# A change to a kernel

A Trainium2 kernel in raw Bass. Each change is traced through the code before it is run; then its result is given, and at the end why.

## The inputs

From the reference program:

~~~python
kernel_name = 'mk_decoder_postln_d1_seqx_r2_e0f250'
~~~

The reference program's inputs, by name, type and shape:

~~~text
x: float32 [8, 512, 512]
ctx_1024: float32 [8, 512, 512]
L0_attn_decay_logit: float32 [512]
L0_attn_W: float32 [512, 512]
L0_attn_b: float32 [512]
L0_attn_conv_w: float32 [512, 1, 5]
L0_attn_conv_b: float32 [512]
L0_xattn_igate_w: float32 [8, 1536]
L0_xattn_igate_b: float32 [8]
L0_xattn_fgate_w: float32 [8, 1536]
L0_xattn_fgate_b: float32 [8]
L0_xattn_ln_scale: float32 [512]
L0_ffn_r1_w: float32 [256, 518]
L0_ffn_r1_b: float32 [256]
L0_ffn_r2_w: float32 [32, 256]
L0_ffn_w_up: float32 [32, 2048, 512]
L0_ffn_w_down: float32 [32, 512, 1024]
L0_ffn_a_up: float32 [16, 256, 512]
L0_ffn_a_down: float32 [16, 512, 128]
~~~

## The kernel

This version passes the check below. Parts that the changes do not touch are left out, as marked.

~~~python
from contextlib import ExitStack
import concourse.bass as bass
from concourse import mybir
F32 = mybir.dt.float32
BF16 = mybir.dt.bfloat16
I32 = mybir.dt.int32
U32 = mybir.dt.uint32
ALU = mybir.AluOpType
ACT = mybir.ActivationFunctionType
AX = mybir.AxisListType
P = 128
NB, T, D = 8, 512, 512
C = D // P
TB = T // P
NT = NB * TB
TAPS, PAD = 5, 2
NH, DH = 8, 64
NE, NG = 32, 16
RH = D // 2
# ... lines 20 to 22 left out
CAP = int(1.25 * NB * T / NE)
CAP2 = CAP - P
NTOK = NB * T
NSTAT = 6
GATE = 40
GROW = 72
NP = NH // 2
VW = DH + 1
PVN = 96
SW = NP * VW
INT = T - P
MASKED = -1e30
R_AT = TB * GROW
# ... lines 36 to 39 left out
        self.t, self.off, self.slot = t, off, off % 2
# ... lines 41 to 58 left out
    def at(self, name, b):
        per = len(self.names)
        return self.sem, b.line(per, self.lead * per + self.index[name] + 1)
# ... lines 62 to 65 left out
    def __init__(self, arena, size, used=0):
        self.arena, self.size, self.used = arena, size, used
    def take(self, *shape, dt=F32):
        n = 1
        for s in shape:
            n *= s
        words = n if dt != BF16 else (n + 1) // 2
        at, self.used = self.used, self.used + words + words % 2
        assert self.used <= self.size, (self.used, self.size)
        v = self.arena[:, at:at + words]
        if dt != F32:
            v = v.bitcast(dt)
        if len(shape) == 2:
            v = v.rearrange("p (a b) -> p a b", a=shape[0])
        if len(shape) == 3:
            v = v.rearrange("p (a b c) -> p a b c", a=shape[0], b=shape[1])
        return v
# ... lines 83 to 94 left out
def decoder_kernel(nc, xT_d, kT_d, v_d, decay_d, WT_d, b_d, cw_d, cb_d, wi_d, wf_d, ib_d, fb_d, ln_d,
# ... lines 96 to 99 left out
    with ctx:
# ... lines 101 to 103 left out
        def steps(name, names, lead=3):
            p = Steps(sem(name), names, lead)
            every[name.split("_")[-1]].append(p)
            return p
# ... lines 108 to 114 left out
        arena = ctx.enter_context(nc.sbuf_tensor("arena", [P, ROOM], F32))
# ... lines 116 to 123 left out
        posh = keep.take(TB)
        sc_all = keep.take(NT // 4, 4 * NE)
        w_all = keep.take(NT, 2)
        e_all = keep.take(NT, 2)
        tid_l = keep.take(2 * NE)
        w_l = keep.take(2 * NE)
        idx_l = keep.take(2 * NE, dt=I32)
        iota_e = keep.take(NE)
        idx_g = [keep.take(2, dt=I32) for _ in range(2)]
# ... lines 133 to 140 stand in the diff
        cw = room.take(C, TAPS)
        cb = room.take(C)
        rb = room.take(C)
        lns = room.take(D)
        r1x = room.take(C, RH)
        r1s = room.take(RH)
# ... lines 147 to 153 stand in the diff
        xT = room.take(C, T + 2 * PAD)
        ST = room.take(C, T)
        cv = room.take(C, T)
        x1 = [room.take(TB, D) for _ in range(2)]
        qT = [room.take(C, T) for _ in range(2)]
        kT = [room.take(C, T) for _ in range(2)]
        qs = [room.take(INT) for _ in range(2)]
        va = [room.take(TB, NH * VW + PVN - VW) for _ in range(2)]
        Dm = [room.take(2 * T) for _ in range(2)]
        vw = room.take(TB - 1, NH, VW)
        St = room.take(TB - 1, NP, VW)
        x2 = [room.take(TB, D) for _ in range(2)]
# ... lines 166 to 179 stand in the diff
        en = [room.take(TB, NH) for _ in range(2)]
        wcol = room.take(TB, NH)
        bn1 = room.take(TB, 6)
        mv1 = room.take(TB, 2)
        rs1 = room.take(TB)
        nb1 = room.take(TB)
        den = room.take(2, TB)
        nz = room.take(TB)
        bn2 = room.take(TB, 6)
# ... lines 189 to 199 left out
        junk = zeros.bitcast(BF16).rearrange("p (a d) -> p a d", a=TB)
        zeros = zeros[:, 0:D]
# ... lines 202 to 211 left out
        Tb = bank[2]
        Bb = bank[3]
        Sp, Pp = two
        ld_first = sem("ld_first_consts")
        ld_c = sem("ld_consts")
        ld_x = sem("ld_x")
        ld_k = [sem(f"ld_k{i}") for i in range(2)]
        ld_v = [sem(f"ld_v{i}") for i in range(2)]
        st_x2 = [sem(f"st_x2_{i}") for i in range(2)]
        st_acc = [sem(f"st_acc{i}") for i in range(2)]
        st_dum = sem("st_dummy_rows")
# ... lines 223 to 229 stand in the diff
        re_t = steps("ret_tensor", [f"w{tb}" for tb in range(TB)])
        n1_a = steps("ln1_scalar", [f"raw{tb}" for tb in range(TB)] + [f"out{tb}" for tb in range(TB)])
        n1_v = steps("ln1_vector", [f"bn{tb}" for tb in range(TB)] + ["aggr"])
# ... lines 233 to 241 stand in the diff
        at_t = steps("att_tensor", [f"s{j}" for j in range(NP)])
        pv_t = steps("pv_tensor", [f"pv{j}" for j in range(NP)])
        at_a = steps("att_scalar", [f"exp{h}" for h in range(NH)])
        at_v = steps("att_vector", [f"mul{j}" for j in range(NP)])
        qs_v = steps("qscale_vector", [f"qs{j}" for j in range(NP)])
        st_t = steps("state_tensor", ["r"] + [f"p{q}" for q in range(TB - 1)])
        st_a = steps("state_scalar", ["S0"])
        st_v = steps("state_vector", ["vw", "m1", "S1", "m2", "S2"])
        ev_v = steps("ev_vector", [x for j in range(NP) for x in (f"neg{j}", f"den{j}", f"eps{j}", f"rec{j}", f"out{j}")])
# ... lines 251 to 254 left out
        ro_a = steps("router_scalar", [f"x{tb}" for tb in range(TB)] + ["st", "h0", "h1", "lg", "exp"])
# ... lines 256 to 259 left out
        b0 = Batch(0, 0)
        bl = Batch(0, NB - 1)
        xc = xT[:, :, PAD:PAD + T]
        room2 = Room(arena, ROOM)
        wu = [room2.take(C, 2 * INTER) for _ in range(2)]
        wd = [room2.take(J, D) for _ in range(2)]
        au = [room2.take(C, 2 * AINT) for _ in range(2)]
        ad = [room2.take(D) for _ in range(2)]
# ... lines 268 to 286 left out
        slot = room2.take(2, NT)
# ... lines 288 to 294 left out
        Lh = [room2.take(LG, P) for _ in range(2)]
        Hh = [room2.take(LG, 2, 2 * NE) for _ in range(2)]
        room3 = Room(arena, ROOM, late)
        xg = [room3.take(2, D) for _ in range(2)]
        xeT = room3.take(C, CAP)
        sg = [room3.take(CAP) for _ in range(2)]
        hact = room3.take(J + 1, CAP)
        yT = room3.take(C, CAP)
        yy = [room3.take(2, D) for _ in range(2)]
        room4 = Room(arena, ROOM)
        fin = [room4.take(TB, D) for _ in range(NB)]
        ln_st = [room4.take(TB, 6) for _ in range(2)]
        ln_mv = [room4.take(TB, 2) for _ in range(2)]
        ln_rs = [room4.take(TB) for _ in range(2)]
# ... lines 309 to 319 left out
        se_v = steps("sel_vector", ["scT0", "scT1", "thr", "upper"] +
                     [x for i in range(NSEL) for x in (f"cmp{i}", f"bit{i}", f"thr{i}")] +
                     ["gt", "need", "off", "eqthr", "eq", "eqscan", "eqoff", "eqok", "eqsel", "sel", "scan",
                      "selbase", "masked", "posT0", "posT1", "oh0", "pr0", "s0", "oh1", "pr1", "s1",
                      "hi", "lo_", "hi2"], 0)
# ... lines 325 to 331 left out
        up_t = steps("up_tensor", [f"up{j}" for j in range(J + 1)], 2)
# ... lines 333 to 350 left out
        def _(sp):
            for done in st_x2 + st_acc:
                sp.sem_inc(done, 16)
            def load_x(b):
                sp.wait_ge(*re_v.at(f"tap{TAPS - 2}_{C - 1}", b - 1))
                sp.dma_start(xc, xT_d[b.line(1)]).then_inc(ld_x, 16)
            def load_context(b):
                sp.wait_ge(*pv_t.at(f"pv{NP - 1}", b - 2))
                sp.dma_start(kT[b.slot], kT_d[b.line(1)]).then_inc(ld_k[b.slot], 16)
                for tb in range(TB):
                    dst = va[b.slot][:, tb, 0:NH * VW].rearrange("p (h w) -> p h w", h=NH)[:, :, 0:DH]
# ... lines 362 to 368 left out
                if a:
                    load_context(n)
                if r:
                    store_x2(n - 2)
                if x2:
                    load_x(n + 2)
            for dst, src in ((a_dec, decay_d), (cw, cw_d), (cb, cb_d), (rb, b_d)):
                sp.dma_start(dst, src).then_inc(ld_first, 16)
            load_x(b0)
# ... lines 378 to 385 stand in the diff
            for rows in (x2_d, acc_d):
                sp.dma_start(rows[NTOK:NTOK + P], zeros).then_inc(st_dum, 16)
                sp.dma_start(rows[NTOK + P:], zeros[0:CAP2]).then_inc(st_dum, 16)
            load_x(b0 + 1)
            sp.wait_ge(*cs_v.at("misc", b0))
            run_pipeline(step)
            sp.wait_ge(*ro_v.at("save", bl))
            sp.wait_ge(*ro_t.at("lg", bl))
            for done in st_x2 + st_acc:
                sp.wait_ge(done, 16 * NB // 2 + 16)
            def load_expert(e, pair):
                s = e.slot
                sp.wait_ge(*up_t.at(f"up{J - 1}", e - 2))
                sp.dma_start(wu[s], wup_d[e.line(1)]).then_inc(ld_wu[s], 16)
                sp.wait_ge(*up_t.at(f"up{J}", e - 2))
# ... lines 401 to 419 left out
        def _(pe):
            start(pe, "tensor")
            pe.wait_ge(ld_c, 16 * NCONST)
            pe.wait_ge(*cs_p.at("iota", b0))
            pe.wait_ge(*cs_v.at("gkv", b0))
            def broadcast_max(b, h):
                if h == 0:
                    pe.wait_ge(*ga_v.at("lo", b))
                    pe.wait_ge(*ga_a.at("mid", b))
                    pe.wait_ge(*qs_v.at(f"qs{NP - 1}", b - 1))
                elif h % 2 or h == 2:
                    pe.wait_ge(*at_a.at(f"exp{h - 1}", b))
                else:
                    pe.wait_ge(*qs_v.at(f"qs{h // 2 - 2}", b))
                pe.matmul(Bb[:, :], identh, upper_h.rearrange("p a t -> p (a t)"), start=True, stop=False)
                pe.matmul(Bb[:, :], sel[:, h, :], bfs[b.slot], start=False, stop=True).then_inc(bc_t(f"bc{h}"), 1)
            def broadcast_decay(b, j):
                if j < NP - 1:
# ... lines 438 to 444 stand in the diff
                w = Wb[tb % 2]
                if tb == 0:
                    pe.wait_ge(*st_a.at("S0", b - 1))
                elif tb == 1:
                    pe.wait_ge(*st_v.at("S1", b - 1))
                else:
                    pe.wait_ge(*n1_a.at(f"raw{tb - 2}", b))
                rows = slice(tb * P, (tb + 1) * P)
                for c in range(C):
# ... lines 454 to 459 left out
                    w = Wb[tb % 2]
                    pe.wait_ge(*n1_a.at(f"out{tb}", b))
                    if tb >= 2:
                        pe.wait_ge(*qt_a.at(f"q{tb - 2}", b))
                    for c in range(C):
                        m = pe.transpose(w[:, c * P:(c + 1) * P], x1[b.slot][:, tb, c * P:(c + 1) * P], ident)
                    m.then_inc(qt_t(f"t{tb}"), 1)
            def gates_k(b, chunks):
                if chunks[0] == 0:
# ... lines 469 to 483 stand in the diff
                pe.wait_ge(*ro_a.at("st", b - 2))
                for tb in range(TB):
                    m = pe.transpose(Tb[:, tb * GROW:(tb + 1) * GROW], gm[0:GROW, tb * P:(tb + 1) * P],
                                     ident[0:GROW, 0:GROW])
# ... lines 488 to 496 stand in the diff
                    if q == 0:
                        pe.wait_ge(*ro_a.at("lg", b - 2))
                    dst = (Wb[0], Wb[1], Tb)[q]
                    for h in range(NH):
                        half = slice(h % 2 * DH, h % 2 * DH + DH)
                        m = pe.matmul(dst[half, h // 2 * VW:(h // 2 + 1) * VW], va[b.slot][:, q, h * VW:h * VW + DH],
                                      vw[:, q, h, :], start=True, stop=True)
                    m.then_inc(st_t(f"p{q}"), 1)
            def scores(b, j):
                if j:
                    pe.wait_ge(*at_v.at(f"mul{j - 1}", b))
                else:
                    pe.wait_ge(*at_v.at(f"mul{NP - 1}", b - 1))
                for tb in range(TB):
                    rows = slice(tb * P, (tb + 1) * P)
                    for r in range(2):
                        half = slice(r * DH, (r + 1) * DH)
                        m = pe.matmul(Sp[:, r * T + tb * P:r * T + (tb + 1) * P], kT[b.slot][half, j, rows],
                                      qT[b.slot][half, j, rows], start=True, stop=True)
                m.then_inc(at_t(f"s{j}"), 1)
            def values(b, j):
# ... lines 518 to 522 left out
                else:
                    pe.wait_ge(*ev_v.at(f"out{NP - 1}", b - 1))
                for r in range(2):
                    h = 2 * j + r
                    for tb in range(TB):
                        pe.matmul(Pp[:, r * T + tb * PVN:r * T + (tb + 1) * PVN],
                                  Dm[j % 2][:, r * T + tb * P:r * T + (tb + 1) * P],
# ... lines 530 to 534 left out
                for q in range(TB - 1):
                    for r in range(2):
                        half = slice(r * DH, (r + 1) * DH)
                        at = r * T + (q + 1) * PVN
# ... lines 539 to 556 left out
            def router_stats(b, before):
                pe.wait_ge(*ro_v.at("stats", b))
                pe.wait_ge(*ro_p.at("l2", b))
                if before:
                    pe.wait_ge(*ga_a.at("relu", b + 2))
# ... lines 562 to 564 left out
                for tb in range(TB):
                    m = pe.transpose(Tb[0:NSTAT, tb * P:(tb + 1) * P], st6[:, tb, :], ident)
# ... lines 567 to 571 left out
            def router_hidden_stats(b):
                pe.wait_ge(*ro_a.at("st", b))
                for k in range(RM):
                    pe.matmul(Wb[k][:, :], r1s[:, k * P:(k + 1) * P], stT, start=False, stop=True)\
                        .then_inc(ro_t(f"h{k}"), 1)
            def router_logits(b):
                pe.wait_ge(*ro_a.at("h1", b))
                for tb in range(TB):
                    for k in range(RM):
                        m = pe.matmul(Wb[0][:, tb * NE:(tb + 1) * NE], hg[:, k, tb * P:(tb + 1) * P],
                                      r2[:, k, :], start=(k == 0), stop=(k == RM - 1))
                m.then_inc(ro_t("lg"), 1)
            def step(n, a, s, r, x1, x2):
# ... lines 585 to 608 left out
                if a:
                    queries(n, (0, 1))
                    gates_k(n, (0, 1))
                    queries(n, (2, 3))
                    gates_k(n, (2, 3))
                if s:
                    broadcast_max(n - 1, 6)
                if r:
                    router_in(n - 2, a, (0, 1))
                if a:
                    gates_q(n, (0, 1))
                if r:
                    router_in(n - 2, a, (2, 3))
                if s:
                    broadcast_max(n - 1, 7)
                if a:
                    gates_q(n, (2, 3))
# ... lines 626 to 631 stand in the diff
                    router_hidden(n - 2, 0)
                    router_hidden(n - 2, 1)
                    router_hidden_stats(n - 2)
                if s:
                    broadcast_decay(n - 1, 3)
                if a:
                    gate_columns(n)
                if r:
                    router_logits(n - 2)
                if s:
# ... lines 642 to 654 left out
            for i in range(NSEL):
                pe.wait_ge(*se_v.at(f"cmp{i}", b0))
                pe.matmul(Tb[:, 0:1], blk, cnt, start=True, stop=True).then_inc(se_t(f"cnt{i}"), 1)
            last = slice(P - 1, P)
            for name, w, after, col in (("gtc", blk, "gt", cnt), ("eqo", low, "eqscan", cmpb[:, NT // 4 - 1, last]),
                                        ("selo", low, "scan", pos[:, NT // 4 - 1, last])):
                pe.wait_ge(*se_v.at(after, b0))
                pe.matmul(Tb[:, 0:1], w, col, start=True, stop=True).then_inc(se_t(name), 1)
# ... lines 663 to 667 left out
            for i in range(2 * NT // LG):
                pe.wait_ge(*li_v.at(f"t{i}", b0))
                for j in range(LG):
                    m = pe.matmul(Tb[:, 0:4 * NE], Lh[i % 2][:, j], Hh[i % 2][:, j].rearrange("p a b -> p (a b)"),
# ... lines 672 to 683 left out
            def up(e, j):
# ... lines 685 to 699 left out
                m.then_inc(up_t(f"up{j}"), 1)
# ... lines 701 to 722 left out
            def expert(e, first, last_):
                up(e, 0)
                if not first:
                    rows_out(e - 1)
                for j in range(1, J + 1):
                    up(e, j)
# ... lines 729 to 735 left out
        def _(act):
            start(act, "scalar")
            act.wait_ge(ld_first, 64)
            act.activation(a_dec, a_dec, ACT.Exp, scale=-1.0).then_inc(cs_a("dec"), 1)
            act.wait_ge(*cs_v.at("tap", b0))
            def inputs(b, c):
# ... lines 742 to 744 left out
                act.activation(ST[:, c, :], xc[:, c, :], ACT.Identity, scale=a_one[:, c:c + 1])\
                    .then_inc(re_a(f"u{c}"), 1)
                act.activation(cv[:, c, :], xc[:, c, :], ACT.Identity, scale=cw[:, c, PAD:PAD + 1],
                               bias=cb[:, c:c + 1]).then_inc(re_a(f"cv{c}"), 1)
            def raw_rows(b, tb):
# ... lines 750 to 752 left out
                act.activation(raw[:, tb, :], Wb[tb % 2][:, :], ACT.Copy).then_inc(n1_a(f"raw{tb}"), 1)
            def norm1_out(b):
                act.wait_ge(*n1_p.at("shift", b))
                act.wait_ge(*l2_v.at("sum", b - 2))
                for tb in range(TB):
                    act.activation(x1[b.slot][:, tb, :], raw[:, tb, :], ACT.Identity, scale=rs1[:, tb:tb + 1],
                                   bias=nb1[:, tb:tb + 1]).then_inc(n1_a(f"out{tb}"), 1)
            def norm3_out(b):
                act.wait_ge(*l2_p.at("shift3", b))
                act.wait_ge(*ro_v.at("stats", b - 1))
                for tb in range(TB):
                    act.activation(x2[b.slot][:, tb, :], x2[b.slot][:, tb, :], ACT.Identity, scale=rs3[:, tb:tb + 1],
# ... lines 765 to 768 left out
                act.wait_ge(*ro_t.at("lg", b - 1))
                for tb in range(TB):
                    m = act.activation(junk2[:, tb, :], x2[b.slot][:, tb, :], ACT.Square,
                                       accum_out=rsq[:, tb:tb + 1])
                m.then_inc(n3_a("sq"), 1)
            def queries(b):
                act.wait_ge(*qs_v.at(f"qs{NP - 1}", b - 2))
                for tb in range(TB):
                    act.wait_ge(*qt_t.at(f"t{tb}", b))
# ... lines 778 to 783 stand in the diff
                act.activation(g_ig[0:NH], Tb[0:NH, :], ACT.Identity, bias=gbias[0:NH]).then_inc(ga_a("ig"), 1)
                act.activation(g_ab[0:NH], Tb[32:GATE, :], ACT.Abs, bias=gbias[32:GATE]).then_inc(ga_a("abs"), 1)
                act.activation(g_rl[0:NH], Tb[32:GATE, :], ACT.Relu, scale=-1.0, bias=nbias[32:GATE])\
                    .then_inc(ga_a("relu"), 1)
                act.wait_ge(*ga_a.at("abs", b))
                act.activation(g_ab[0:NH], g_ab[0:NH], ACT.Exp, scale=-1.0).then_inc(ga_a("exp"), 1)
                act.wait_ge(*ga_a.at("exp", b))
# ... lines 791 to 796 stand in the diff
                act.wait_ge(*ga_v.at("r1", b))
                act.activation(g_m0[0:NH], g_r[0:NH], ACT.Copy).then_inc(ga_a("m0"), 1)
                act.activation(bfs[b.slot][32:GATE], g_r[0:NH], ACT.Copy).then_inc(ga_a("mid"), 1)
# ... lines 800 to 807 stand in the diff
                act.wait_ge(*at_a.at(f"exp{NH - 1}", b - 2))
                act.wait_ge(*st_v.at("vw", b - 1))
                cols = Tb[:, 0:TB * GROW].rearrange("p (a g) -> p a g", a=TB)
                act.activation(gcol[b.slot], cols[:, :, 0:NH], ACT.Copy).then_inc(ga_a("gcol"), 1)
                act.activation(en[b.slot], cols[:, :, 32:32 + NH], ACT.Exp).then_inc(ga_a("en"), 1)
                act.activation(wcol, cols[:, :, 64:64 + NH], ACT.Exp).then_inc(ga_a("w"), 1)
            def decays(b, h):
                act.wait_ge(*bc_t.at(f"bc{h}", b))
                if h >= 4:
# ... lines 817 to 819 left out
                if h == 0:
                    act.wait_ge(*ga_a.at("gcol", b))
                d = Dm[h // 2 % 2][:, h % 2 * T:(h % 2 + 1) * T]
                for tb in range(TB):
                    m = act.activation(d[:, tb * P:(tb + 1) * P], Bb[:, tb * P:(tb + 1) * P], ACT.Exp,
                                       bias=gcol[b.slot][:, tb, h:h + 1])
                m.then_inc(at_a(f"exp{h}"), 1)
            def first_state(b):
                act.wait_ge(*st_t.at("p0", b))
                act.activation(St[:, 0].rearrange("p j w -> p (j w)"), Wb[0][:, 0:SW], ACT.Copy).then_inc(st_a("S0"), 1)
            def router_1(b, before):
# ... lines 831 to 833 left out
                for tb in range(TB):
                    act.wait_ge(*ro_t.at(f"x{tb}", b))
                    act.activation(x2T[:, :, tb * P:(tb + 1) * P],
                                   Wb[tb % 2][:, :].rearrange("p (c t) -> p c t", c=C), ACT.Copy)\
                        .then_inc(ro_a(f"x{tb}"), 1)
            def router_stats(b):
                act.wait_ge(*ro_t.at("st", b))
                act.activation(stT[0:NSTAT], Tb[0:NSTAT, :], ACT.Copy).then_inc(ro_a("st"), 1)
            def router_2(b, k):
                act.wait_ge(*ro_t.at("lg", b - 1))
                act.wait_ge(*ro_t.at(f"h{k}", b))
                act.activation(hg[:, k, :], Wb[k][:, :], ACT.Gelu, bias=r1b[:, k:k + 1]).then_inc(ro_a(f"h{k}"), 1)
            def router_3(b):
                act.wait_ge(*ro_t.at("lg", b))
                act.wait_ge(*ro_v.at("lsub", b - 1))
                act.activation(lg, Wb[0][:, 0:TB * NE].rearrange("p (a e) -> p a e", a=TB), ACT.Copy)\
                    .then_inc(ro_a("lg"), 1)
            def router_4(b):
                act.wait_ge(*ro_v.at("lsub", b))
                act.activation(pr, pr, ACT.Exp).then_inc(ro_a("exp"), 1)
            def step(n, a, s, r, x1, x2):
# ... lines 855 to 881 left out
                    queries(n)
                if s:
                    decays(n - 1, 6)
                if r:
                    router_1(n - 2, a)
                if x1:
                    inputs(n + 1, 2)
                if s:
                    decays(n - 1, 7)
# ... lines 891 to 896 stand in the diff
                if a:
                    gates_3(n)
                    gates_4(n)
                if r:
                    router_2(n - 2, 0)
                    router_2(n - 2, 1)
                if a:
                    gates_f(n)
                if r:
# ... lines 906 to 911 stand in the diff
                if r:
                    router_4(n - 2)
            for c in range(C):
                inputs(b0, c)
            act.wait_ge(ld_c, 16 * NCONST)
            run_pipeline(step)
            def rows_in(e):
                act.wait_ge(*up_t.at(f"up{J}", e - 1))
                for k in range(2):
                    act.wait_ge(*xr_t.at(f"x{k}", e))
                    act.activation(xeT[:, 2 * k:2 * k + 2, :],
                                   Xb[k][:, 0:2 * CAP].rearrange("p (c t) -> p c t", c=2), ACT.Copy)\
                        .then_inc(xr_a(f"x{k}"), 1)
            def expert(e, first, last):
                for j in range(J + 1):
                    act.wait_ge(*up_t.at(f"up{j}", e))
# ... lines 928 to 933 left out
                if not last:
                    rows_in(e + 1)
                act.wait_ge(*yr_t.at("y1", e - 1))
                for k in range(2):
                    act.wait_ge(*dn_t.at(f"d{k}", e))
                    act.activation(yT[:, 2 * k:2 * k + 2, :],
                                   Db[k][:, 0:2 * CAP].rearrange("p (c t) -> p c t", c=2), ACT.Copy)\
                        .then_inc(dn_a(f"d{k}"), 1)
            rows_in(b0)
            run_experts(act, expert)
# ... lines 944 to 950 stand in the diff
                dve.memset(t[:, :, 0:NH * VW].rearrange("p a (h w) -> p a h w", h=NH)[:, :, :, DH:VW], 1.0)
            dve.memset(negh, -0.5)
            dve.memset(posh, 0.5)
            dve.memset(ones, 1.0).then_inc(cs_v("misc"), 1)
            dve.wait_ge(ld_first, 64)
            dve.wait_ge(*cs_a.at("dec", b0))
            dve.tensor_scalar(a_dec, a_dec, 1.0, None, ALU.add).then_inc(cs_v("dec1"), 1)
            dve.wait_ge(*cs_v.at("dec1", b0))
            dve.reciprocal(a_dec, a_dec).then_inc(cs_v("dec2"), 1)
# ... lines 960 to 962 left out
            dve.tensor_scalar(cw[:, :, PAD:PAD + 1], cw[:, :, PAD:PAD + 1], 1.0, None, ALU.add).then_inc(cs_v("tap"), 1)
            dve.wait_ge(*cs_v.at("tap", b0))
            def retained(b, c):
                dve.wait_ge(*re_a.at(f"u{c}", b))
                dve.tensor_tensor_scan(ST[:, c, :], a_dec[:, c:c + 1].to_broadcast([P, T]), ST[:, c, :], 0.0,
                                       ALU.mult, ALU.add).then_inc(re_v(f"scan{c}"), 1)
                dve.wait_ge(*re_a.at(f"cv{c}", b))
                for i, k in enumerate(k for k in range(TAPS) if k != PAD):
                    if i:
                        dve.wait_ge(*re_v.at(f"tap{i - 1}_{c}", b))
                    dve.scalar_tensor_tensor(cv[:, c, :], xT[:, c, k:k + T], cw[:, c, k:k + 1], cv[:, c, :],
                                             ALU.mult, ALU.add).then_inc(re_v(f"tap{i}_{c}"), 1)
# ... lines 975 to 985 left out
            def weigh(b, j):
                dve.wait_ge(*at_a.at(f"exp{2 * j + 1}", b))
                dve.wait_ge(*at_t.at(f"s{j}", b))
                d = Dm[j % 2]
                dve.scalar_tensor_tensor(d, Sp[:, :], DH ** -0.5, d, ALU.mult, ALU.mult).then_inc(at_v(f"mul{j}"), 1)
            def scale_queries(b, j):
# ... lines 992 to 996 left out
                dve.tensor_tensor(qs[j % 2], qT[b.slot][:, j, P:T], Bb[:, 0:INT], ALU.mult).then_inc(qs_v(f"qs{j}"), 1)
            def weigh_values(b):
                dve.wait_ge(*ga_a.at("w", b))
# ... lines 1000 to 1004 left out
            def later_states(b):
                for q in (1, 2):
# ... lines 1007 to 1011 left out
                    r = Tb[:, R_AT:R_AT + 2 * NP].rearrange("p (j k) -> p j k", k=2)[:, :, q - 1:q]
                    new = (Wb[1], Tb)[q - 1][:, 0:SW].rearrange("p (j w) -> p j w", j=NP)
                    dve.scalar_tensor_tensor(St[:, q], St[:, q - 1], DH ** 0.5, r.to_broadcast([P, NP, VW]),
# ... lines 1015 to 1017 left out
            def head_out(b, j):
                pv = Pp[:, :].rearrange("p (r t) -> p r t", r=2)[:, :, 0:TB * PVN].rearrange("p r (a w) -> p r a w", a=TB)
                dve.wait_ge(*pv_t.at(f"pv{j}", b))
                if j == 0:
                    dve.wait_ge(*ga_a.at("en", b))
# ... lines 1023 to 1029 left out
                else:
                    dve.wait_ge(*ev_v.at(f"out{NP - 1}", b - 1))
                floor = en[b.slot].rearrange("p a h -> p h a")[:, 2 * j:2 * j + 2, :]
                dve.scalar_tensor_tensor(den, pv[:, :, :, DH], -1.0, floor, ALU.mult, ALU.max).then_inc(ev_v(f"neg{j}"), 1)
                dve.wait_ge(*ev_v.at(f"neg{j}", b))
                dve.tensor_tensor(den, pv[:, :, :, DH], den, ALU.max).then_inc(ev_v(f"den{j}"), 1)
# ... lines 1036 to 1040 left out
                dst = x2[b.slot].rearrange("p a (h d) -> p h a d", d=DH)[:, 2 * j:2 * j + 2]
                dve.tensor_tensor(dst, pv[:, :, :, 0:DH], den.unsqueeze(3).to_broadcast([P, 2, TB, DH]), ALU.mult)\
                    .then_inc(ev_v(f"out{j}"), 1)
            def norm2_stats(b):
                dve.wait_ge(*l2_p.at("shift3", b - 1))
                dve.wait_ge(*ev_v.at(f"out{NP - 1}", b))
# ... lines 1047 to 1054 left out
                for tb in range(TB):
                    m = dve.scalar_tensor_tensor(x2[b.slot][:, tb, :], x2[b.slot][:, tb, :], mv2[:, tb, 0:1], lns, ALU.subtract, ALU.mult)
# ... lines 1057 to 1074 left out
            def gates_2(b):
                dve.wait_ge(*ga_a.at("log", b))
                dve.wait_ge(*ga_a.at("relu", b))
                dve.wait_ge(*ga_p.at("fromend", b - 1))
                dve.tensor_tensor_scan(g_cs[0:NH], g_rl[0:NH], g_ab[0:NH], 0.0, ALU.add, ALU.add).then_inc(ga_v("cum"), 1)
                dve.wait_ge(*ga_v.at("cum", b))
                dve.wait_ge(*ga_t.at("cols", b - 1))
                dve.tensor_tensor(gm[0:NH], g_ig[0:NH], g_cs[0:NH], ALU.add).then_inc(ga_v("g"), 1)
                dve.wait_ge(*ga_v.at("g", b))
                dve.tensor_tensor_scan(g_m[0:NH], gm[0:NH], gm[0:NH], -3.0e38, ALU.max, ALU.max).then_inc(ga_v("max"), 1)
                dve.wait_ge(*ga_v.at("max", b))
                dve.tensor_tensor(gm[32:GATE], g_cs[0:NH], g_m[0:NH], ALU.subtract).then_inc(ga_v("neg"), 1)
            def gates_3(b):
                dve.wait_ge(*ga_a.at("hi", b))
                dve.scalar_tensor_tensor(g_r[0:NH], g_m[0:NH], -1.0, bfs[b.slot][0:NH], ALU.mult, ALU.subtract)\
                    .then_inc(ga_v("r1"), 1)
# ... lines 1091 to 1096 stand in the diff
                dve.wait_ge(*ro_v.at("stats", b - 1))
                for tb in range(TB):
                    m = dve.tensor_scalar(junk[:, tb, :], x2[b.slot][:, tb, :], -SPARSE, None, ALU.is_gt)
                m.then_inc(ro_v("above"), 1)
                dve.wait_ge(*ro_v.at("above", b))
                for tb in range(TB):
                    m = dve.scalar_tensor_tensor(junk[:, tb, :], x2[b.slot][:, tb, :], SPARSE, junk[:, tb, :], ALU.is_lt,
                                                 ALU.mult, accum_out=nz[:, tb:tb + 1])
                m.then_inc(ro_v("cnt"), 1)
            def router_extreme(b, k):
# ... lines 1107 to 1110 left out
            def router_stats(b):
# ... lines 1112 to 1116 left out
                dve.scalar_tensor_tensor(rvar, rsq, 1.0 / (D - 1.0), rt, ALU.mult, ALU.subtract).then_inc(ro_v("var"), 1)
# ... lines 1118 to 1120 left out
            def softmax_1(b):
# ... lines 1122 to 1125 left out
                dve.tensor_tensor(pr, lg, nmx.unsqueeze(2).to_broadcast([P, TB, NE]), ALU.subtract)\
                    .then_inc(ro_v("lsub"), 1)
            def softmax_2(b):
                dve.wait_ge(*ro_a.at("exp", b))
# ... lines 1130 to 1163 left out
            def step(n, a, s, r, x1, x2):
# ... lines 1165 to 1200 left out
                    retained(n + 1, 2)
                if s:
                    scale_queries(n - 1, 2)
                    weigh(n - 1, 3)
                    head_out(n - 1, 2)
                if a:
                    gates_2(n)
                    gates_3(n)
                    gates_4(n)
# ... lines 1210 to 1216 stand in the diff
                    head_out(n - 1, 3)
                if r:
                    softmax_1(n - 2)
                if a:
                    weigh(n, 0)
                    later_states(n)
                if r:
                    softmax_2(n - 2)
                    top_two(n - 2)
            for c in range(C):
                retained(b0, c)
                if c == 0:
                    dve.wait_ge(ld_c, 16 * NCONST)
                    dve.tensor_scalar(nbias[32:GATE], gbias[32:GATE], -1.0, None, ALU.mult)
                    dve.tensor_tensor(wgk, wgk, wgv, ALU.add).then_inc(cs_v("gkv"), 1)
# ... lines 1232 to 1244 left out
            for i in range(NSEL):
# ... lines 1246 to 1248 left out
                dve.tensor_scalar(bit, Tb[:, 0:1], float(CAP), float(1 << (MAXBIT - i)), ALU.is_lt, ALU.mult)\
# ... lines 1250 to 1257 left out
            dve.tensor_scalar(need, Tb[:, 0:1], -1.0, float(CAP), ALU.mult, ALU.add).then_inc(se_v("need"), 1)
# ... lines 1259 to 1269 left out
            dve.tensor_copy(base, Tb[:, 0:1]).then_inc(se_v("eqoff"), 1)
# ... lines 1271 to 1279 left out
            dve.tensor_copy(base, Tb[:, 0:1]).then_inc(se_v("selbase"), 1)
# ... lines 1281 to 1298 left out
            dve.tensor_scalar(shi, slot, float(P), None, ALU.is_gt).then_inc(se_v("hi"), 1)
            dve.wait_ge(*se_v.at("hi", b0))
# ... lines 1301 to 1322 left out
            dve.tensor_copy(tid_l, Tb[:, 0:2 * NE]).then_inc(lf_v("tid"), 1)
            dve.tensor_copy(w_l, Tb[:, 2 * NE:4 * NE]).then_inc(lf_v("w"), 1)
# ... lines 1325 to 1338 left out
            def expert(e, first, last):
# ... lines 1340 to 1354 left out
            for i in range(NB + 1):
# ... lines 1356 to 1366 left out
                if i:
                    b, p = Batch(0, i - 1), (i - 1) % 2
                    dve.wait_ge(*fi_p.at("rstd", b))
                    for tb in range(TB):
                        m = dve.tensor_scalar(fin[i - 1][:, tb, :], fin[i - 1][:, tb, :], ln_mv[p][:, tb, 0:1],
                                              ln_rs[p][:, tb:tb + 1], ALU.subtract, ALU.mult)
                    m.then_inc(fi_v("out"), 1)
        @block.gpsimd
        def _(pool):
            start(pool, "pool")
            def select(ap, pattern, base_, mult, op, fill, done):
                pool.affine_select(out=ap, in_=ap, pattern=pattern, compare_op=op, fill=fill, base=base_,
                                   channel_multiplier=mult).then_inc(done, 1)
            pool.memset(ident, 0.0).then_inc(cs_p("ident0"), 1)
            pool.wait_ge(*cs_p.at("ident0", b0))
            select(ident, [[-1, P]], 0, 1, ALU.not_equal, 1.0, cs_p("ident"))
            pool.memset(sel, 0.0).then_inc(cs_p("sel0"), 1)
            for q in range(3):
                pool.wait_ge(*cs_p.at(f"sel{q}", b0))
# ... lines 1386 to 1397 stand in the diff
            def power(var, rs, eps, done_eps, wait_eps, done):
                pool.tensor_scalar(rs, var, eps, None, ALU.add).then_inc(done_eps, 1)
                pool.wait_ge(*wait_eps)
                pool.tensor_tensor(rs, rs, negh, ALU.pow).then_inc(done, 1)
            def affine(mv, rs, nb, done, b, tail):
                pool.tensor_scalar(rs, mv[:, :, 1], LN_EPS, None, ALU.add).then_inc(done("eps" + tail), 1)
                pool.tensor_scalar(nb, mv[:, :, 0], -1.0, None, ALU.mult).then_inc(done("minus" + tail), 1)
                pool.wait_ge(*done.at("eps" + tail, b))
                pool.tensor_tensor(rs, rs, negh, ALU.pow).then_inc(done("rstd" + tail), 1)
                pool.wait_ge(*done.at("rstd" + tail, b))
                pool.wait_ge(*done.at("minus" + tail, b))
                pool.tensor_tensor(nb, nb, rs, ALU.mult).then_inc(done("shift" + tail), 1)
            def roots(b):
                pool.wait_ge(*ro_v.at("var", b))
                pool.tensor_scalar(rvar, rvar, 0.0, None, ALU.max).then_inc(ro_p("clamp"), 1)
                pool.wait_ge(*ro_p.at("clamp", b))
                pool.tensor_tensor(st6[:, :, 1], rvar, posh, ALU.pow).then_inc(ro_p("std"), 1)
                pool.tensor_tensor(st6[:, :, 4], rsq, posh, ALU.pow).then_inc(ro_p("l2"), 1)
# ... lines 1416 to 1422 stand in the diff
                gm3 = gm.rearrange("p (a t) -> p a t", a=TB)
                ends = m3[:, 0:TB - 1, P - 1:P].to_broadcast([NH, TB - 1, P])
                pool.tensor_tensor(gm3[64:64 + NH, 0:TB - 1], gm3[0:NH, 0:TB - 1], ends, ALU.subtract)\
                    .then_inc(ga_p("toend"), 1)
                pool.wait_ge(*ga_p.at("toend", b))
                pool.tensor_tensor(g_rel[0:NH], m3[:, 1:], ends, ALU.subtract).then_inc(ga_p("fromend"), 1)
            def step(n, a, s, r, x1, x2):
                if r:
                    pool.wait_ge(*l2_v.at("aggr2", n - 2))
# ... lines 1432 to 1450 left out
            for i, d in enumerate((0, -1, 1, -2, 2, -3, 3)):
                pool.wait_ge(*se_p.at(f"blk{i}", b0))
                if d < 0:
                    select(low, [[-1, P]], -32 * d, 1, ALU.not_equal, 1.0, se_p(f"low{-d}"))
                select(blk, [[-1, P]], -32 * d, 1, ALU.not_equal, 1.0, se_p(f"blk{i + 1}"))
            pool.iota(iota_l, pattern=[[1, P]], base=1, channel_multiplier=0, allow_small_or_imprecise_dtypes=True)
            pool.iota(iota_h, pattern=[[1, 2 * NE]], base=0, channel_multiplier=0, allow_small_or_imprecise_dtypes=True)
            pool.iota(tid, pattern=[[P, NT]], base=1, channel_multiplier=1, allow_small_or_imprecise_dtypes=True)
            pool.iota(iota_s.rearrange("p (e k) -> p e k", k=2), pattern=[[0, NE], [P, 2]], base=NTOK + 1,
# ... lines 1460 to 1502 left out
def kernel(**inputs):
# ... lines 1504 to 1510 left out
    def column(a):
        return a.reshape(-1, P).T
    arrays = {
        "xT": chunks(np.swapaxes(g["x"], 1, 2)),
        "kT": chunks(np.swapaxes(g["ctx_1024"], 1, 2)),
        "v": np.swapaxes(g["ctx_1024"].reshape(NB, TB, P, NH, DH), 1, 2),
        "decay": column(g["attn_decay_logit"]),
        "WT": chunks(g["attn_W"].T),
# ... lines 1519 to 1521 left out
        "wi": chunks(g["xattn_igate_w"].T),
        "wf": chunks(g["xattn_fgate_w"].T),
# ... lines 1524 to 1526 left out
        "r1x": chunks(g["ffn_r1_w"][:, :D].T),
        "r1s": g["ffn_r1_w"][:, D:].T,
        "r1b": column(g["ffn_r1_b"]),
        "r2": chunks(g["ffn_r2_w"].T),
# ... lines 1531 to 1541 left out
    out = nc.dram_tensor("out", (NB, T, D), F32, kind="ExternalOutput")
# ... lines 1543 to 1545 left out
~~~

## The check

Each version is built for the chip and then run in the instruction-level simulator with its race detector on. The run must end, and the outputs must be finite and agree with the reference within bounds. A version can fail by a data race, a semaphore race, a deadlock, NaN or inf, wrong values, a read of memory that it has not written, or a refusal by the build. The simulator fills memory that was never written with NaN and refuses most reads of bytes that still belong to an earlier tile. The race detector takes semaphore waits and drains, with what follows from them, as order. Queue order serves between TensorE's matmuls and transposes, except in the row-tile case below; on another engine it does not order a compute instruction's write after an earlier compute instruction's read, whatever the distance. It also counts as data races, when nothing orders them, two engines on one PSUM bank and 32-partition quadrant, reads included; two matmuls from different row tiles of one tiling mode into one bank and quadrant; and two Pool instructions in which different Q7 cores both read or both write the same 16 partitions, the cores being counted from each operand's start partition. A wait on an engine's compute instruction covers its earlier compute instructions. Most reads of SBUF or PSUM bytes last written under another tensor's name are refused, padding included.

## Change 1, to the kernel above

~~~diff
--- before.py
+++ after.py
@@ -133,8 +133,10 @@
         idx_s = [keep.take(2, dt=I32) for _ in range(2)]
         room = Room(arena, ROOM)
         WT = room.take(C, D)
-        wgq = room.take(C, GATE)
-        wgk = room.take(C, GATE)
+        wgq = room.take(C, 32)
+        wgk = room.take(C, 32)
+        gsum = room.take(GATE)
+        gpart = room.take(T)
         gbias = room.take(1)
         a_dec = room.take(C)
         a_one = room.take(C)
@@ -147,7 +149,7 @@
         r1b = room.take(RM)
         r2 = room.take(RM, NE)
         sel = room.take(NH, P, dt=BF16)
-        selF = room.take(NP, P)
+        selF = room.take(NP, P, dt=BF16)
         identh = room.take(P, dt=BF16)
         upper_h = room.take(TB, P, dt=BF16)
         nbias = room.take(1)
@@ -166,14 +168,16 @@
         x2T = room.take(C, T)
         raw = x2T.rearrange("p c t -> p (c t)").rearrange("p (a d) -> p a d", a=TB)
         hg = room.take(RM, T)
-        wgv = hg[:, 0, 0:C * GATE].rearrange("p (c g) -> p c g", c=C)
+        wgv = hg[:, 0, 0:C * 32].rearrange("p (c g) -> p c g", c=C)
         junk2 = hg.rearrange("p k t -> p (k t)").bitcast(BF16).rearrange("p (a d) -> p a d", a=TB)
         stT = room.take(T)
         zeros = room.take(2 * D)
         g_ab, g_rl, g_ig, g_cs, g_m, g_r = (room.take(T) for _ in range(6))
         g_m0 = room.take(T, dt=BF16)
         g_rel = room.take(TB - 1, P)
-        Fr = [room.take(INT) for _ in range(2)]
+        Fr = [room.take(INT, dt=BF16) for _ in range(2)]
+        Ff = g_rel.rearrange("p a t -> p (a t)")
+        Fm = room.take(INT, dt=BF16)
         gm = room.take(T)
         bfs = [room.take(T, dt=BF16) for _ in range(2)]
         gcol = [room.take(TB, NH) for _ in range(2)]
@@ -223,7 +227,8 @@
         cs_v = steps("const_vector", ["misc", "dec1", "dec2", "tap", "gkv"], 0)
         cs_a = steps("const_scalar", ["dec"], 0)
         cs_p = steps("const_pool", ["ident0", "ident"] + [f"sel{q}" for q in range(4)] +
-                     ["selF0", "selF", "up0", "up", "identh", "iota"], 0)
+                     [f"selF{q}" for q in range(4)] + ["up0", "up", "identh", "gsum0"] +
+                     [f"gs{c}{k}" for c in range(C) for k in range(2)] + ["iota"], 0)
         re_a = steps("ret_scalar", [x for c in range(C) for x in (f"u{c}", f"cv{c}")])
         re_v = steps("ret_vector", [x for c in range(C) for x in
                                     [f"scan{c}"] + [f"tap{k}_{c}" for k in range(TAPS - 1)]])
@@ -233,9 +238,9 @@
         n1_p = steps("ln1_pool", ["eps", "minus", "rstd", "shift"])
         qt_t = steps("qT_tensor", [f"t{tb}" for tb in range(TB)])
         qt_a = steps("qT_scalar", [f"q{tb}" for tb in range(TB)])
-        ga_t = steps("gate_tensor", ["gates_k", "gates", "cols"])
-        ga_a = steps("gate_scalar", ["ig", "abs", "relu", "exp", "log", "hi", "m0", "mid", "F", "gcol", "en", "w"])
-        ga_v = steps("gate_vector", ["cum", "g", "max", "neg", "r1", "lo"])
+        ga_t = steps("gate_tensor", ["gates_k", "parts", "gates", "cols"])
+        ga_a = steps("gate_scalar", ["parts", "ig", "abs", "relu", "exp", "log", "hi", "m0", "mid", "F", "Fhi", "gcol", "en", "w", "Fm", "Fmid"])
+        ga_v = steps("gate_vector", ["cum", "g", "max", "neg", "r1", "lo", "Fr", "Flo"])
         ga_p = steps("gate_pool", ["toend", "fromend"])
         bc_t = steps("max_tensor", [f"bc{h}" for h in range(NH)])
         fb_t = steps("decay_tensor", [f"f{j}" for j in range(NP)])
@@ -378,8 +383,8 @@
             sp.dma_start(WT, WT_d).then_inc(ld_c, 16)
             sp.wait_ge(*cs_v.at("misc", b0))
             for dst, src in ((wgq[:, :, 0:NH], wi_d[:, 0:C]), (wgk[:, :, 0:NH], wi_d[:, C:2 * C]),
-                             (wgv[:, :, 0:NH], wi_d[:, 2 * C:]), (wgq[:, :, 32:GATE], wf_d[:, 0:C]),
-                             (wgk[:, :, 32:GATE], wf_d[:, C:2 * C]), (wgv[:, :, 32:GATE], wf_d[:, 2 * C:]),
+                             (wgv[:, :, 0:NH], wi_d[:, 2 * C:]), (wgq[:, :, NH:2 * NH], wf_d[:, 0:C]),
+                             (wgk[:, :, NH:2 * NH], wf_d[:, C:2 * C]), (wgv[:, :, NH:2 * NH], wf_d[:, 2 * C:]),
                              (gbias[0:NH], ib_d), (gbias[32:GATE], fb_d), (lns, ln_d.to_broadcast([P, D])),
                              (r1x, r1x_d), (r1s[0:NSTAT], r1s_d), (r1b, r1b_d), (r2, r2_d)):
                 sp.dma_start(dst, src).then_inc(ld_c, 16)
@@ -438,7 +443,9 @@
                     pe.wait_ge(*at_a.at(f"exp{2 * j + 3}", b))
                 else:
                     pe.wait_ge(*qs_v.at(f"qs{j - 1}", b))
-                pe.matmul(Bb[:, 0:INT], selF[0:NH, j, :], Fr[b.slot][0:NH, :], start=True, stop=True)\
+                pe.wait_ge(*ga_v.at("Flo", b))
+                pe.wait_ge(*ga_a.at("Fmid", b))
+                pe.matmul(Bb[:, 0:INT], selF[0:GROW, j, :], Fr[b.slot][0:GROW, :], start=True, stop=True)\
                     .then_inc(fb_t(f"f{j}"), 1)
             def retention(b, tb):
                 pe.wait_ge(*re_v.at(f"tap{TAPS - 2}_{C - 1}", b))
@@ -469,15 +476,18 @@
                     pe.wait_ge(ld_k[b.slot], b.landed())
                     pe.wait_ge(*st_v.at("S2", b - 1))
                 for c in chunks:
-                    m = pe.matmul(Tb[0:GATE, :], wgk[:, c, :], kT[b.slot][:, c, :], start=(c == 0), stop=False)
+                    m = pe.matmul(Tb[32 * c:32 * c + 32, :], wgk[:, c, :], kT[b.slot][:, c, :], start=True, stop=False)
                 if chunks[-1] == C - 1:
                     m.then_inc(ga_t("gates_k"), 1)
             def gates_q(b, chunks):
                 pe.wait_ge(*qt_a.at(f"q{TB - 1}", b))
                 for c in chunks:
-                    m = pe.matmul(Tb[0:GATE, :], wgq[:, c, :], qT[b.slot][:, c, :], start=False, stop=(c == C - 1))
+                    m = pe.matmul(Tb[32 * c:32 * c + 32, :], wgq[:, c, :], qT[b.slot][:, c, :], start=False, stop=True)
                 if chunks[-1] == C - 1:
-                    m.then_inc(ga_t("gates"), 1)
+                    m.then_inc(ga_t("parts"), 1)
+            def gates_sum(b):
+                pe.wait_ge(*ga_a.at("parts", b))
+                pe.matmul(Tb[0:GATE, :], gsum, gpart, start=True, stop=True).then_inc(ga_t("gates"), 1)
             def gate_columns(b):
                 pe.wait_ge(*ga_v.at("neg", b))
                 pe.wait_ge(*ga_p.at("toend", b))
@@ -488,9 +498,11 @@
                 m.then_inc(ga_t("cols"), 1)
             def state(b):
                 pe.wait_ge(*ga_a.at("w", b))
+                pe.wait_ge(*ga_v.at("Flo", b))
+                pe.wait_ge(*ga_a.at("Fmid", b))
                 for j in range(NP):
-                    m = pe.matmul(Tb[:, R_AT + 2 * j:R_AT + 2 * j + 2], selF[0:NH, j, :],
-                                  Fr[b.slot][0:NH, P - 1:2 * P:P], start=True, stop=True)
+                    m = pe.matmul(Tb[:, R_AT + 2 * j:R_AT + 2 * j + 2], selF[0:GROW, j, :],
+                                  Fr[b.slot][0:GROW, P - 1:2 * P:P], start=True, stop=True)
                 m.then_inc(st_t("r"), 1)
                 pe.wait_ge(*st_v.at("vw", b))
                 for q in range(TB - 1):
@@ -626,6 +638,9 @@
                 if s:
                     broadcast_decay(n - 1, 2)
                     values(n - 1, 2)
+                if a:
+                    gates_sum(n)
+                if s:
                     scores(n - 1, 3)
                 if r:
                     router_stats(n - 2, a)
@@ -778,6 +793,9 @@
                     act.activation(qT[b.slot][:, :, tb * P:(tb + 1) * P],
                                    Wb[tb % 2][:, :].rearrange("p (c t) -> p c t", c=C), ACT.Copy)\
                         .then_inc(qt_a(f"q{tb}"), 1)
+            def gates_0(b):
+                act.wait_ge(*ga_t.at("parts", b))
+                act.activation(gpart, Tb[:, :], ACT.Copy).then_inc(ga_a("parts"), 1)
             def gates_1(b):
                 act.wait_ge(*ga_v.at("lo", b - 1))
                 act.wait_ge(*ga_t.at("gates", b))
@@ -791,6 +809,7 @@
                 act.activation(g_ab[0:NH], g_ab[0:NH], ACT.Ln, bias=1.0).then_inc(ga_a("log"), 1)
             def gates_3(b):
                 act.wait_ge(*ga_v.at("max", b))
+                act.wait_ge(*ga_v.at("Flo", b - 1))
                 act.wait_ge(*bc_t.at(f"bc{NH - 1}", b - 2))
                 act.activation(bfs[b.slot][0:NH], g_m[0:NH], ACT.Copy, scale=-1.0).then_inc(ga_a("hi"), 1)
             def gates_4(b):
@@ -800,8 +819,13 @@
             def gates_f(b):
                 act.wait_ge(*ga_p.at("fromend", b))
                 act.wait_ge(*fb_t.at(f"f{NP - 1}", b - 2))
-                act.activation(Fr[b.slot][0:NH], g_rel[0:NH].rearrange("p a t -> p (a t)"), ACT.Exp, scale=-1.0)\
-                    .then_inc(ga_a("F"), 1)
+                act.activation(Ff[0:NH], Ff[0:NH], ACT.Exp, scale=-1.0).then_inc(ga_a("F"), 1)
+                act.wait_ge(*ga_a.at("F", b))
+                act.activation(Fr[b.slot][0:NH], Ff[0:NH], ACT.Copy).then_inc(ga_a("Fhi"), 1)
+            def gates_g(b):
+                act.wait_ge(*ga_v.at("Fr", b))
+                act.activation(Fm[0:NH], g_r[0:NH, 0:INT], ACT.Copy).then_inc(ga_a("Fm"), 1)
+                act.activation(Fr[b.slot][32:GATE], g_r[0:NH, 0:INT], ACT.Copy).then_inc(ga_a("Fmid"), 1)
             def gates_5(b):
                 act.wait_ge(*ga_t.at("cols", b))
                 act.wait_ge(*ev_v.at(f"den{NP - 1}", b - 2))
@@ -891,6 +915,7 @@
                 if x1:
                     inputs(n + 1, 3)
                 if a:
+                    gates_0(n)
                     gates_1(n)
                 if r:
                     router_stats(n - 2)
@@ -906,6 +931,7 @@
                     router_3(n - 2)
                 if a:
                     gates_5(n)
+                    gates_g(n)
                     decays(n, 0)
                     decays(n, 1)
                     first_state(n)
@@ -944,7 +970,7 @@
         @block.vector
         def _(dve):
             start(dve, "vector")
-            for t in (xT[:, :, 0:PAD], xT[:, :, PAD + T:], wgq, wgk, wgv, gm, stT, r1s, bfs[0], bfs[1], zeros):
+            for t in (xT[:, :, 0:PAD], xT[:, :, PAD + T:], wgq, wgk, wgv, gm, Fr[0], Fr[1], stT, r1s, bfs[0], bfs[1], zeros):
                 dve.memset(t, 0.0)
             for t in va:
                 dve.memset(t[:, :, NH * VW:], 0.0)
@@ -1091,6 +1117,14 @@
             def gates_4(b):
                 dve.wait_ge(*ga_a.at("m0", b))
                 dve.tensor_tensor(bfs[b.slot][64:64 + NH], g_r[0:NH], g_m0[0:NH], ALU.subtract).then_inc(ga_v("lo"), 1)
+            def gates_f(b):
+                dve.wait_ge(*ga_a.at("Fhi", b))
+                dve.wait_ge(*ga_a.at("mid", b))
+                dve.wait_ge(*ga_v.at("lo", b))
+                dve.tensor_tensor(g_r[0:NH, 0:INT], Ff[0:NH], Fr[b.slot][0:NH], ALU.subtract).then_inc(ga_v("Fr"), 1)
+            def gates_g(b):
+                dve.wait_ge(*ga_a.at("Fm", b))
+                dve.tensor_tensor(Fr[b.slot][64:64 + NH], g_r[0:NH, 0:INT], Fm[0:NH], ALU.subtract).then_inc(ga_v("Flo"), 1)
             def router_sparse(b):
                 dve.wait_ge(st_dum, 64)
                 dve.wait_ge(*n3_a.at(f"out{TB - 1}", b))
@@ -1210,7 +1244,9 @@
                 if s:
                     scale_queries(n - 1, 3)
                 if a:
+                    gates_f(n)
                     weigh_values(n)
+                    gates_g(n)
                 if x1:
                     retained(n + 1, 3)
                 if s:
@@ -1386,12 +1422,22 @@
                 select(sel, [[-1, NH], [0, P]], -32 * q, 1, ALU.not_equal, 1.0, cs_p(f"sel{q + 1}"))
             pool.memset(selF, 0.0).then_inc(cs_p("selF0"), 1)
             pool.wait_ge(*cs_p.at("selF0", b0))
-            select(selF.rearrange("p j (r d) -> p j r d", r=2), [[-2, NP], [-1, 2], [0, DH]], 0, 1, ALU.not_equal,
-                   DH ** -0.5, cs_p("selF"))
+            for q in range(3):
+                if q:
+                    pool.wait_ge(*cs_p.at(f"selF{q}", b0))
+                select(selF.rearrange("p j (r d) -> p j r d", r=2), [[-2, NP], [-1, 2], [0, DH]], -32 * q, 1, ALU.not_equal,
+                       DH ** -0.5, cs_p(f"selF{q + 1}"))
             pool.memset(upper_h, 0.0).then_inc(cs_p("up0"), 1)
             pool.wait_ge(*cs_p.at("up0", b0))
             select(upper_h, [[0, TB], [1, P]], 0, -1, ALU.is_ge, MASKED, cs_p("up"))
             pool.tensor_copy(identh, ident).then_inc(cs_p("identh"), 1)
+            pool.memset(gsum, 0.0).then_inc(cs_p("gsum0"), 1)
+            last = "gsum0"
+            for c in range(C):
+                for k in range(2):
+                    pool.wait_ge(*cs_p.at(last, b0))
+                    last = f"gs{c}{k}"
+                    select(gsum[:, 32 * k:32 * k + NH], [[-1, NH]], -32 * c - NH * k, 1, ALU.not_equal, 1.0, cs_p(last))
             pool.iota(iota_e, pattern=[[1, NE]], base=0, channel_multiplier=0,
                       allow_small_or_imprecise_dtypes=True).then_inc(cs_p("iota"), 1)
             pool.wait_ge(*cs_v.at("misc", b0))
@@ -1416,7 +1462,7 @@
             def gate_chunks(b):
                 pool.wait_ge(*ga_v.at("max", b))
                 pool.wait_ge(*ga_t.at("cols", b - 1))
-                pool.wait_ge(*ga_a.at("F", b - 1))
+                pool.wait_ge(*ga_v.at("Fr", b - 1))
                 pool.wait_ge(*ro_p.at("l2", b - 2))
                 pool.wait_ge(*n1_p.at("shift", b))
                 m3 = g_m[0:NH].rearrange("p (a t) -> p a t", a=TB)
~~~

### Trace

1. Hunks in order.
- Allocation: `wgq`, `wgk` shrink to [C,32]; new `gsum` [128,40] and `gpart` [128,512], fp32.
- `selF` becomes bf16; `wgv` view narrows to 32 columns.
- `Fr` becomes bf16; `Ff` aliases `g_rel`; new bf16 `Fm`.
- `cs_p`, `ga_t`, `ga_a`, `ga_v` gain step names.
- Forget-gate weights load into columns 8:16.
- `broadcast_decay` and `state` contract 72 rows and wait on `Flo`, `Fmid`.
- `gates_k`/`gates_q` write `Tb[32c:32c+32]`; new `gates_sum` writes `Tb[0:40]`, placed after `values(n-1,2)`.
- ACT: new `gates_0`; `gates_3` waits `Flo(b-1)`; `gates_f` works in place on `Ff` and writes `Fr[0:8]`; new `gates_g` writes `Fm`, `Fr[32:40]`.
- DVE: memset of `Fr`; new `gates_f` writes `g_r`; `gates_g` writes `Fr[64:72]`.
- Pool: three `selF` selects, `gsum` built, `gate_chunks` waits `Fr(b-1)` in place of `F(b-1)`.

2. Space per partition: +40 +512 words (`gsum`, `gpart`), +192 (`Fm`); −64 (`wgq`, `wgk`), −256 (`selF`), −384 (`Fr`). Net +40 words, 160 bytes. `ROOM` is left out, so no total can be formed.

3. Increment order against the name lists. ACT per batch: parts, ig…log, hi, m0, mid, F, Fhi, gcol, en, w, Fm, Fmid: equal to the list. DVE: cum, g, max, neg, r1, lo, Fr, Flo. PE: gates_k, parts, gates, cols. Pool: selF0..selF3, up0, up, identh, gsum0, gs00..gs31, iota. All agree.

4. Partial groups. Chunk c opens with `start=True` at partitions 32c, c=0..3: quadrants 0, 1, 2, 3 of bank 2. The Trainium skill, "PSUM — Partial Sum Buffer", states that the first-matmul flag clears bits only on the quadrants written, and that groups in different quadrants of one bank are independent. Each `gates_q` matmul then adds onto its own quadrant. All have K=128, one row tile. M=32 fills the quadrant, so all 128×512 values are written before `gates_0` copies `Tb[:, :]`; columns 16:32 of the weights are memset to 0.

5. `gsum`: `select` fills where base + p − i = 0. For k=0, p = 32c + i; for k=1, p = 32c + 8 + i into columns 32:40. Output rows 0:8 sum the input-gate rows of four chunks, rows 32:40 the forget-gate rows, which `gates_1` reads. PE's wait on `iota` covers the earlier Pool instructions. `selF` fills p = 32q + 2j + r with 0.125, exact in bf16; rows 8:32 and 40:64 of `Fr` are memset zero. hi + mid + lo reconstructs F; `Fm` and `Fr[32:40]` round the same `g_r`.

6. `Tb` and `gpart`. `gates_0` waits `ga_t parts`; `gates_sum` waits `ga_a parts`, so the overwrite of `Tb[0:40]` follows ACT's read. Is `gpart(b)` written after `gates_sum(b-1)` read it? `ga_t parts(b)` follows `gates_sum(b-1)` on PE and covers it. New quadrants 2, 3 of `Tb` in `gates_k`: the latest earlier readers are `later_states(b-1)`, covered by `S2(b-1)`, and ACT `gates_5(b-1)`, reached through `vw(b-1)` waiting `w(b-1)` before `S2`. ACT `router_stats` of the previous step precedes `w(b-1)` on ACT. Ordered.

7. Deadlock? PE step n: `gates_q`, `broadcast_decay(n-1,2)` needs `exp7(n-1)`, which precedes `gates_0` on ACT; `Flo(n-1)` is last step's. `gates_sum` precedes `scores(n-1,3)`, and DVE `weigh(n-1,3)` precedes `gates_2(n)`: `gates_sum` needs only `parts`, not DVE. PE `router_stats` waits `relu(b+2)`, after `gates_sum`. DVE `gates_f(n)` needs `Fhi`; ACT reaches it after `router_2`, needing PE `h0`, `h1`, issued before `gate_columns`. DVE `scale_queries(n-1,3)` needs `f3(n-1)`, issued next. ACT `gates_g` needs `Fr`; DVE `gates_g` needs `Fm`; PE `state` needs both; `weigh_values` needs `w` only in its printed line. PE lines 642–654 and the rest of `weigh_values` are left out. If `broadcast_max(n,0)` and `(n,1)` precede `state`, `bc1` needs `exp0(n)`, after ACT `gates_g`, which needs only `Fr`. No cycle in the printed lines. For b=0 the waits on b−1 fall under the lead of 3.

8. `g_r`. Readers of batch b: ACT `m0`, `mid`, DVE `lo`. DVE `gates_f` waits `mid` and `lo` before overwriting. Next readers: ACT `Fm`, `Fmid`, DVE `Flo`. The next write is DVE `r1(b+1)`, waiting `hi(b+1)`, which follows `Fmid(b)` on ACT, and whose wait `Flo(b)` covers the DVE read. Closed: the wait on `max(b+1)` just before it in `gates_3` already covers `Flo(b)`.

9. `Ff`/`g_rel`. Pool `fromend(b)` overwrites; readers were ACT `F`, `Fhi` and DVE `Fr` of b−1. `Fr(b-1)` waited `Fhi(b-1)`, so the one wait covers all. `g_m` reads by Pool against the next `max` write stay under `gates_2` waiting `fromend(b-1)`. The removed `F(b-1)` wait is implied.

10. `Fm`. ACT writes `Fm(b)`; DVE `Flo(b-1)` read it. ACT waited `Flo(b-1)` in `gates_3(b)`, earlier on its queue. DVE reads after `Fm(b)`. DVE's read of `g_r` in `gates_g` follows its own write `Fr(b)`: `Fm(b)` came after ACT waited `Fr(b)`, so order follows.

11. `Fr[slot]`. PE reads rows 0:72 in `state(b)` and `broadcast_decay(b,0..3)`. ACT's writes in batch b+2 follow its wait `f3(b)`, which covers `state(b)` earlier on PE. DVE's `Flo(b+2)` follows `Fhi(b+2)` through `gates_f`. RAW: PE waits `Flo` and `Fmid`; `Fhi` precedes `Fmid`. The first memset precedes `misc`; ACT waits `tap` after it, and PE `gkv`. DVE's read of `Fr[0:8]` in `gates_f` and ACT's write of rows 32:40 are disjoint.

12. Legality. DVE `gates_f` and `gates_g` have both SBUF inputs starting at partition 0; output at 64 differs only in the out operand, a quadrant start. Mixed fp32/bf16 inputs are converted to fp32 inside. Matmuls pair bf16 with bf16 (`selF`, `Fr`), fp32 with fp32 (`gsum`, `gpart`). The Trainium skill, "TensorE: Matmul & The Clock Gate", gives output starts 0/32/64/96 as column tiles, so c=3 at 96 is allowed; it also notes a quadrant-3 bug for one weight bus, with no stated refusal. The memset of bf16 `Fr` is 384 elements at aligned addresses. The strided moving operand `P-1:2*P:P` starts at element 127, 2-byte aligned. `state` now has K=72, removing a small row tile; `broadcast_decay` writes 384 fp32 columns, within a bank. All SBUF tiles that the change adds or resizes live in one tensor, `arena`, so aliasing changes no name.

13. Pool neighbours. The `gsum` selects are chained by waits on `last`; the memset follows `identh` on another buffer. All start at partition 0, so cores match. `selF1` follows the `selF0` wait; q=1, 2 wait on the previous select.

14. Weighing. No printed line leaves a new access unordered, and the arithmetic keeps the function. The riskiest new access is DVE `r1(b+1)` overwriting `g_r` and ACT overwriting `Fm` while `Flo(b)` reads them; `act.wait_ge(*ga_v.at("Flo", b - 1))` names that read, and the `max` wait just before it already covers it. Remaining risk lies in the 160 bytes of growth and the fp32 column tile at partition 96. The version is expected to pass.

Verdict before the run: it passes the check (chance of passing: 70 in 100).

### Result

The version passed the check. It also gave the right result on a Trainium2 chip.

## Why change 1 passed

A near version failed with a data race:

~~~text
RaceCondition: Single-core race (core 0)
WRITE(arena) without proper synchronization with prior op READ(arena) which is DVE instruction #76, but this WRITE is only synchronized with DVE instructions through #75.
Prior Instruction I-5654 : DVE TensorTensor wait:S[gate_scalar]>=56 out=[dt.bfloat16@arena_set+6689276:[[103040, 8], [1, 512]]] in=[dt.float32@arena_set+45118:[[51520, 8], [1, 512]], dt.bfloat16@arena_set+91260:[[103040, 8], [1, 512]]] op=AluOpType.subtract  update:S[gate_vector]++1
[cut]
~~~

From that version to this one:

~~~diff
--- before.py
+++ after.py
@@ -1121,4 +1121,5 @@
                 dve.wait_ge(*ga_a.at("Fhi", b))
                 dve.wait_ge(*ga_a.at("mid", b))
+                dve.wait_ge(*ga_v.at("lo", b))
                 dve.tensor_tensor(g_r[0:NH, 0:INT], Ff[0:NH], Fr[b.slot][0:NH], ALU.subtract).then_inc(ga_v("Fr"), 1)
             def gates_g(b):
~~~

The change reuses `g_r` as scratch for the residual of the bf16 split of `Ff`. That reuse is the easiest place to break. DVE `gates_4` reads `g_r[0:NH]` and `g_m0` to write `bfs[b.slot][64:64 + NH]`. Shortly after, DVE `gates_f` overwrites `g_r[0:NH, 0:INT]`.

The check's rule is that queue order on an engine other than TensorE does not order a write after an earlier read. The waits on `Fhi` and `mid` do not cover that read. ACT and the Pool step before it wait on `ga_v` only up to `r1`, the instruction just before `lo`. The line `dve.wait_ge(*ga_v.at("lo", b))` closes the gap.

The near version lacked it. Its message names the prior read as I-5654, a DVE subtract of 8 partitions × 512, fp32 minus bf16 into bf16. It waits `gate_scalar>=56`, which is 3·16 + 7 + 1, so `m0` of batch 0. That is `gates_4`, DVE #76. The write was synchronized only through #75, likely `r1`. The write itself is cut from the message. The printed code points to the `Fr` subtract in `gates_f`: it is the next write of `g_r`, and the added wait stands directly before it. The next write of the other operand, `g_m0`, already follows ACT's wait on `lo` in `gates_1` of the next batch.

The Trainium skill, "VectorE: DVE Perf Modes", measures same-engine read-after-write only. The near version on a chip: not run.

The trace in hindsight. Step 8 decided it: "DVE `gates_f` waits `mid` and `lo` before overwriting" names the line the near version lacked. Step 14 ranked the `Flo(b - 1)` wait as riskiest; the near run points at the `lo` wait instead.

Step 2's net of +40 words, 160 bytes, recounts correctly. Step 2 rested on the left-out `ROOM`. Step 7 rested on left-out PE and `weigh_values` lines and on a stated guess about where `state` sits.

The build, simulator and chip results settle the two open doubts. The growth fits, and the fp32 matmul output at partition 96 is accepted and gives correct values.

To carry over. When a change reuses a buffer as scratch on VectorE, list every earlier reader, including those on the same engine. Check that the new write is ordered after each reader: by a wait on its increment or on that of a later compute instruction of its engine, directly or through a chain that reaches that far, or by a drain with what follows from it.
